# Two-layer graph network: ARMA convolution, relational convolution, normalised residual blocks

A Trainium2 kernel in raw Bass, and a series of changes to it. Each change is traced through the code, then its result is given.

The kernel treats the edges as 200 columns of 128 rows in 25 iterations of two groups of four columns, while a dense lane handles the nodes in chunks. Most stages are software pipelines of depth 3: `overlapped` calls a body with flags `on`, so that body `it` starts item `it`, continues item `it - 1` and finishes item `it - 2`. SP loads and stores, the Pool engine gathers, PE transposes and multiplies into the eight PSUM banks, ACT squares, takes roots and evacuates, and DVE centres, scales, sums segments with a running scan and adds residuals. Most of the pipelines' buffers have slots chosen by the parity of the item or by q. Counting semaphores on each `Norm` and on each stage order the engines, and inside the pipelines the wait values are computed from the item number.

## The inputs

The reference program's inputs, by name, type and shape:

~~~text
x: float32 [100000, 64]
src: int32 [25000]
dst: int32 [25000]
edge_type_8: int32 [25000]
edge_weight: float32 [25000]
L0_gnn_init_weight: float32 [2, 64, 64]
L0_gnn_weight: float32 [1, 2, 64, 64]
L0_gnn_root_weight: float32 [2, 2, 64, 64]
L0_gnn_bias: float32 [2, 2, 1, 64]
L0_gnn_bn_gamma: float32 [64]
L0_gnn_bn_beta: float32 [64]
L0_gnn_bn_mean: float32 [64]
L0_gnn_bn_var: float32 [64]
L1_gnn_weight: float32 [8, 64, 64]
L1_gnn_self_loop_w: float32 [64, 64]
~~~

## The kernel

This version passes the check below. Parts that the changes do not touch are left out, as marked.

~~~python
import concourse.bass as bass
from concourse import mybir
from contextlib import ExitStack
class Norm:
    def __init__(self, sb, sem, name, fp32, rows, tiles, stats, at):
        self.rows, self.tiles = rows, tiles
        self.xc = sb(name + "_xc", [128, 2, tiles, 64], fp32)
        self.sq = sb(name + "_sq", [128, 2, tiles, 64], fp32)
        self.sum = sb(name + "_sum", [128, 2, tiles], fp32)
        self.h = sb(name + "_h", [128, 2, tiles, 64], fp32)
        self.hT = sb(name + "_hT", [128, 2, tiles // 2, 128], fp32)
        self.var, self.inv = [[t[:, at + q * tiles:at + (q + 1) * tiles] for q in range(2)] for t in stats]
        self.total = sem(name + "_total")
        self.centred = sem(name + "_centred")
        self.squared = sem(name + "_squared")
        self.spread = sem(name + "_spread")
        self.hidden = sem(name + "_hidden")
        self.turned = sem(name + "_turned")
        self.taken = sem(name + "_taken")
        self.product = sem(name + "_product")
        self.added = sem(name + "_added")
        self.done = sem(name + "_done")
class Lane:
    def __init__(self, sb, sem, name, fp32, rows, tiles, stats, at, turn_banks, banks1, banks2):
        self.rows, self.tiles = rows, tiles
        self.norm1 = Norm(sb, sem, name + "_n1", fp32, rows, tiles, stats, at)
        self.norm2 = Norm(sb, sem, name + "_n2", fp32, rows, tiles, stats, at + 2 * tiles)
        self.x1 = sb(name + "_x1", [128, 2, tiles, 64], fp32)
        self.turn_banks = turn_banks
        self.norm1.banks, self.norm2.banks = banks1, banks2
def gnn_kernel(nc, x, src, dst, edge_type, edge_weight, init_weight, weight, root_weight, bias,
               bn_gamma, bn_beta, bn_mean, bn_var, rel_weight, self_loop, out):
    fp32, i32 = mybir.dt.float32, mybir.dt.int32
    ALU = mybir.AluOpType
    ACT = mybir.ActivationFunctionType
    AX = mybir.AxisListType
    N, F = x.shape
    E = src.shape[0]
    R = rel_weight.shape[0]
    EPS = 1e-5
    COLS = 200
    EP = E // COLS
    GROUP = 4
    GROUPS = COLS // GROUP
    ITERS = GROUPS // 2
    PAIRS = ITERS // 2
    ROWS = 128 * COLS
    DT = 8
    DP = N // (DT * 2 * GROUPS)
    CHUNK = DT * DP
    NOWHERE = 131071
    assert EP * COLS == E and DP * DT * 2 * GROUPS == N and F == 64 and ITERS % 2 == 1
    ctx = ExitStack()
    with ctx:
        def sb(name, shape, dt):
            return ctx.enter_context(nc.sbuf_tensor(name, shape, dt))
        def sem(name):
            return ctx.enter_context(nc.semaphore(name))
        def dram(name, shape, dt=fp32):
            return nc.dram_tensor(name, shape, dt).ap()
# ... lines 61 to 66 left out
        def by_col(t):
            return t[0:ROWS, :].rearrange("(p j) f -> p j f", j=COLS)
# ... lines 69 to 89 left out
        look = sb("look", [128, 2 * COLS + 1], fp32)
        slot_i = sb("slot_i", [128, COLS], i32)
        dstx_i = sb("dstx_i", [128, COLS], i32)
        dsto_i = sb("dsto_i", [128, COLS], i32)
        patch_i = sb("patch_i", [128, 1], i32)
        patchf = sb("patchf", [128, 1], fp32)
        mask = sb("mask", [128, COLS, R], fp32)
        pair_mask = sb("pair_mask", [128, COLS, R // 2], fp32)
        half_mask = sb("half_mask", [128, COLS, 2], fp32)
        carry_in = sb("carry_in", [128, 128], fp32)
        carry_back = sb("carry_back", [128, 128], fp32)
        diag = sb("diag", [128, 2, 128], fp32)
        srcT = sb("srcT", [COLS // 2, 2, 128], fp32)
# ... lines 103 to 120 left out
        w_loopT = sb("w_loopT", [128, 128], fp32)
        w_rel = sb("w_rel", [128, R // 4, 2 * F], fp32)
        bnv = sb("bnv", [128, 4, F], fp32)
        bvec = sb("bvec", [128, 2, F], fp32)
        bns = sb("bns", [128, F], fp32)
        bn_t = sb("bn_t", [128, F], fp32)
        bias_row = sb("bias_row", [1, DT, F], fp32)
        xr = sb("xr", [128, 4 * GROUP, F], fp32)
        hr = sb("hr", [128, 4 * GROUP, F], fp32)
        cat = sb("cat", [128, 4 * GROUP, 2 * F], fp32)
        ar = sb("ar", [128, 4 * GROUP, F], fp32)
        ur = sb("ur", [128, 4 * GROUP, F], fp32)
        tr = sb("tr", [128, 4 * GROUP, F], fp32)
        state = sb("state", [128, 4 * GROUP, F], fp32)
        idx = sb("idx", [128, 4, GROUP], i32)
        msg = sb("msg", [128, 2, GROUP, F], fp32)
        sbc = sb("sbc", [128, 4, GROUP * 128], fp32)
        past_first = sb("past_first", [128, 2, GROUP * 128], fp32)
        pick = sb("pick", [128, 2, GROUP * 128], fp32)
        found = sb("found", [128, 2, GROUP, COLS], fp32)
        dropped = sb("dropped", [128, 2, GROUP, COLS], fp32)
        catT, reluT = past_first, pick
        spread = sb("spread", [128, 2, GROUP, R // 2, F], fp32)
        spreadT = sb("spreadT", [128, 2, 2, 4 * 128], fp32)
        halves = sb("halves", [128, GROUP, 2, F], fp32)
        patch_row = sb("patch_row", [128, F], fp32)
        patched = sb("patched", [128, F], fp32)
# ... lines 148 to 150 left out
        bank = ctx.enter_context(nc.psum_tensor("bank", [128, 8, 512], fp32))
        EDGE_STATS, DENSE_STATS = 4 * GROUP, 4 * DT
        STATS = EDGE_STATS + DENSE_STATS
# ... lines 154 to 213 left out
        S3_OUT = ((1, 2), (6, 7))
        def turns(par):
            return PAIRS + 1 if par == 0 else PAIRS
        def each_iteration(eng, body):
# ... lines 218 to 220 left out
                body(2 * k, 0, k)
                body(2 * k + 1, 1, k)
            body(2 * PAIRS, 0, PAIRS)
        def overlapped(eng, body, depth):
            def at(i, k=None):
                body(i, i % 2, i // 2, [0 <= i - d < ITERS for d in range(depth)])
            for i in range(4):
                at(i)
            with eng.Fori(2, PAIRS) as k:
                body(2 * k, 0, k, [True] * depth)
                body(2 * k + 1, 1, k, [True] * depth)
            for i in range(2 * PAIRS, ITERS + depth - 1):
                at(i)
        def earlier(it, par, k, by):
            if by == 2:
                return it - 2, par, k - 1
            return it - 1, 1 - par, (k if par == 1 else k - 1)
        def wait_past(eng, s, value):
            if not (isinstance(value, int) and value <= 0):
                eng.wait_ge(s, value)
        def cols(it, q):
            return bass.ds(2 * GROUP * it + GROUP * q, GROUP)
        def slots(par):
            return slice(2 * GROUP * par, 2 * GROUP * par + 2 * GROUP)
        def slot(par, q):
            s = 2 * par + q
            return slice(GROUP * s, GROUP * s + GROUP)
        def wide(ap, n):
            return ap.unsqueeze(2).to_broadcast([ap.shape[0], ap.shape[1], n])
        def dense_rows(t, it):
            return t[bass.ds(2 * CHUNK * it, 2 * CHUNK), :].rearrange(
                "(c p t) f -> p c (t f)", c=2, t=DT)
        @block.sync
        def _(eng):
# ... lines 255 to 260 left out
            for k in range(2):
# ... lines 262 to 266 left out
                eng.dma_start(w_loop[h, h], self_loop).then_inc(weights_in, 16)
                eng.dma_start(bvec[:, k, :], bias[1, k].to_broadcast([128, F])).then_inc(weights_in, 16)
            eng.dma_start(w_next[:, :], weight[0].rearrange("k f o -> (k f) o")).then_inc(weights_in, 16)
            eng.dma_start(b_arma[:, :], bias[0].rearrange("k a o -> (k o) a")).then_inc(weights_in, 16)
# ... lines 271 to 275 left out
            for k, v in enumerate((bn_gamma, bn_beta, bn_mean, bn_var)):
                eng.dma_start(bnv[:, k, :], v.unsqueeze(0).to_broadcast([128, F])).then_inc(weights_in, 16)
            eng.wait_ge(const, 1)
            for k in range(3):
# ... lines 280 to 283 left out
            eng.wait_ge(src_out, 16)
            def store(stage_base, it, par, k, ring, where, done):
                eng.dma_start(by_col(where)[:, bass.ds(2 * GROUP * it, 2 * GROUP), :],
                              ring[:, slots(par), :]).then_inc(done[par], 16)
            def load(it, par, ring, where, s):
                eng.dma_start(ring[:, slots(par), :],
                              by_col(where)[:, bass.ds(2 * GROUP * it, 2 * GROUP), :]).then_inc(s[par], 16)
            def spilling(load_part, *store_parts):
                def body(it, par, k, on):
                    if on[0]:
                        load_part(it, par, k)
                    for d, part in enumerate(store_parts):
                        if on[d + 1]:
                            part(*earlier(it, par, k, d + 1))
                overlapped(eng, body, 1 + len(store_parts))
            def gather_done(stage, par, k):
                for q in range(2):
                    eng.wait_ge(gathered[2 * par + q], 16 * GROUP * (stage * turns(par) + k + 1))
# ... lines 302 to 307 left out
            def store0(it, par, k):
                gather_done(0, par, k)
                store(0, it, par, k, xr, xd_dram, x_spilled)
            spilling(load0, store0)
            def load_dense(base, it, par, k):
                wait_past(eng, dense.norm1.done, base * 2 * ITERS + 2 * it - 2)
                eng.dma_start(dx[0:DP, 2 * par:2 * par + 2, :], dense_rows(x, base * ITERS + it)
                              ).then_inc(dense_in[par], 16)
            def store_dense(base, it, par, k):
                eng.wait_ge(dense.norm2.done, base * 2 * ITERS + 2 * it + 2)
                eng.dma_start(dense_rows(out, base * ITERS + it), dout[0:DP, 2 * par:2 * par + 2, :]
                              ).then_inc(dense_out[par], 16)
            def store1(it, par, k):
                gather_done(1, par, k)
                store(1, it, par, k, xr, xs_dram, x_spilled)
                eng.wait_ge(edge.norm1.hidden, 2 * it + 2)
                store(1, it, par, k, hr, hs_dram, h_spilled)
            def store_sums(stage, it, par, k):
                eng.wait_ge(scanned, stage * COLS + 2 * GROUP * it + 2 * GROUP + 1)
                store(stage, it, par, k, state, table[stage], t_spilled)
            def store1_late(it, par, k):
                store_sums(0, it, par, k)
                store_dense(0, it, par, k)
# ... lines 331 to 333 left out
            def load2(it, par, k):
                wait_past(eng, cat_turned, 2 * it - 2)
                eng.dma_start(cat[:, slots(par), F:2 * F],
                              by_col(hs_dram)[:, bass.ds(2 * GROUP * it, 2 * GROUP), :]).then_inc(h_in[par], 16)
                load_dense(1, it, par, k)
            def store2(it, par, k):
                eng.wait_ge(root_taken, 2 * it + 2)
                store(2, it, par, k, ur, us_dram, u_spilled)
            def store2_late(it, par, k):
                store_sums(1, it, par, k)
                store_dense(1, it, par, k)
# ... lines 345 to 348 left out
            def load3(it, par, k):
                wait_past(eng, x1_made, 2 * it - 2)
                load(it, par, xr, xs_dram, xu_in)
                load(it, par, ur, us_dram, xu_in)
# ... lines 353 to 355 left out
            def load4(it, par, k):
                wait_past(eng, edge.norm1.done, 2 * it - 2)
                load(it, par, xr, xd_dram, xu_in)
                load(it, par, ur, table[1], xu_in)
            def load4_late(it, par, k):
                wait_past(eng, edge.norm2.done, 2 * it - 2)
                load(it, par, tr, table[2], t2_in)
# ... lines 363 to 382 left out
            def await_count(s, value):
                wait_past(eng, s, value)
                eng.sem_inc(pool_passed, 1)
            def place_idx(stage, it, par, q, indices):
                eng.tensor_copy(idx[:, 2 * par + q, :], indices[:, cols(it, q)]).then_inc(idx_set, 1)
                await_count(idx_set, stage * GROUPS + 2 * it + q + 1)
# ... lines 389 to 397 left out
            def gather0(it, par, k):
                await_count(x_spilled[par], 16 * k)
                for q in range(2):
                    gather(0, it, par, q, dstx_i, x, xr)
            each_iteration(eng, gather0)
            def gather1(it, par, k):
                await_count(x_spilled[par], 16 * (turns(par) + k))
                for q in range(2):
                    await_count(edge.norm1.centred, 2 * it + q - 3)
                    gather(1, it, par, q, src_i, x, xr)
# ... lines 408 to 421 left out
            def gather2(it, par, k):
                for q in range(2):
                    await_count(cat_turned, 2 * it + q - 3)
                    gather(2, it, par, q, slot_i, table[0][:, :], cat)
            each_iteration(eng, gather2)
            patch(1)
            def gather3(it, par, k):
                for q in range(2):
                    await_count(summed, 2 * it + q - 3)
                    gather(3, it, par, q, slot_i, table[1][:, :], ar)
# ... lines 432 to 449 left out
        def act_square(eng, norm, q, n):
            eng.wait_ge(norm.centred, n + 1)
            eng.activation(norm.sq[0:norm.rows, q], norm.xc[0:norm.rows, q], ACT.Square
                           ).then_inc(norm.squared, 1)
        def act_roots(eng, norms, lo, hi):
            for norm, n in norms:
                eng.wait_ge(norm.spread, n + 2)
            eng.activation(std[:, lo:hi], var[:, lo:hi], ACT.Sqrt, bias=eps[:, :], scale=1.0 / F
                           ).then_inc(rooted_all, 1)
        def act_take(eng, lane, norm, q, n):
            eng.wait_ge(norm.turned, n + 1)
            pairs = lane.tiles // 2
# ... lines 462 to 466 left out
        def _(eng):
# ... lines 468 to 470 left out
            eng.wait_ge(pool_chain, 2)
            eng.activation(bn_t[:, :], bnv[:, 3, :], ACT.Sqrt, bias=eps[:, :]).then_inc(rooted, 1)
            def node_network(lane, n, on, more, extra, lo, hi):
                if on[0]:
                    for norm, m in extra:
# ... lines 476 to 492 left out
            def body1(it, par, k, on):
                node_network(dense, 2 * it, on, lambda: None, [(edge.norm1, 2 * it)], 0, STATS)
            overlapped(eng, body1, 3)
            def body2(it, par, k, on):
                def turn_cat(q):
                    eng.wait_ge(cat_turned, 2 * it + q + 1)
                    eng.activation(catT[:, q, :], bank[:, 0, :], ACT.Copy).then_inc(cat_taken, 1)
                def relu_arma(q):
                    eng.wait_ge(arma_done, 2 * it + q + 1)
                    eng.activation(reluT[:, q, :], bank[:, 0, :], ACT.Relu, bias=b_arma[:, :]
                                   ).then_inc(arma_relu, 1)
                def take_root(q):
                    if q == 0:
                        wait_past(eng, u_spilled[par], 16 * k)
                    eng.wait_ge(arma_out, 2 * it + 2)
                    eng.activation(ur[:, slot(par, q), :],
                                   bank[:, 1, GROUP * F * q:GROUP * F * (q + 1)]
                                   .rearrange("p (t f) -> p t f", f=F), ACT.Copy).then_inc(root_taken, 1)
                todo = [lambda: turn_cat(0), lambda: relu_arma(0), lambda: turn_cat(1), lambda: relu_arma(1)]
                def more():
                    if todo:
                        todo.pop(0)()
                if on[0]:
# ... lines 516 to 536 left out
            def body4(it, par, k, on):
                if on[0]:
                    for q in range(2):
                        act_square(eng, edge.norm1, q, 2 * GROUPS + 2 * it + q)
                if on[1]:
                    for q in range(2):
                        act_square(eng, edge.norm2, q, 2 * it - 2 + q)
                if on[0] or on[1]:
                    act_roots(eng, ([(edge.norm1, 2 * GROUPS + 2 * it)] if on[0] else [])
                              + ([(edge.norm2, 2 * it - 2)] if on[1] else []), 0, EDGE_STATS)
                for norm, m, yes in ((edge.norm1, 2 * it, on[0]), (edge.norm2, 2 * it - 2, on[1])):
                    for q in range(2):
                        if yes:
                            act_take(eng, edge, norm, q, m + q)
            overlapped(eng, body4, 3)
        def pe_layer(eng, lane, norm, q, n, hidden_n, w, with_bias):
            P = lane.rows
            pairs = lane.tiles // 2
            eng.wait_ge(norm.hidden, hidden_n + 1)
            for a in range(pairs):
                last = nc.tensor.transpose(bank[:, lane.turn_banks[q], 128 * a:128 * a + P],
                                           norm.h[0:P, q, 2 * a:2 * a + 2, :].rearrange("p t f -> p (t f)"),
                                           ident[0:P, 0:P])
            last.then_inc(norm.turned, 1)
            b = norm.banks[q]
            wait_past(eng, norm.done, n - 1)
            if with_bias:
                nc.tensor.matmul(bank[0:P, b, 0:lane.tiles * F], ones[0:1, 0:P],
                                 bias_row[:, 0:lane.tiles, :].rearrange("p t f -> p (t f)"),
                                 start=True, stop=False)
            eng.wait_ge(norm.taken, n + 1)
            for a in range(pairs):
                last = nc.tensor.matmul(bank[0:P, b, 128 * a:128 * a + 128], norm.hT[:, q, a, 0:P], w[:, :],
                                        start=not with_bias, stop=(a == pairs - 1 or not with_bias))
            last.then_inc(norm.product, 1)
        def pe_network(eng, lane, n, hidden_n, on):
            for q in range(2):
                if on[0]:
# ... lines 575 to 579 left out
        def _(eng):
# ... lines 581 to 594 left out
            eng.wait_ge(weights_in, 16 * 22)
            nc.tensor.transpose(bank[:, 3, 0:128], w_loop[:, :], ident[:, :]).then_inc(shown, 1)
            eng.wait_ge(ready0, 3)
            def body0(it, par, k):
                for q in range(2):
                    eng.wait_ge(picked, 2 * it + q + 1)
                    wait_past(eng, matched, 2 * it + q - 1)
                    for t in range(GROUP):
                        last = nc.tensor.matmul(bank[:, 4 * q + t, 0:2 * COLS + 1],
                                                pick[:, q, 128 * t:128 * t + 128], look[:, :],
                                                start=True, stop=True)
                    last.then_inc(looked, 1)
            each_iteration(eng, body0)
            eng.wait_ge(matched, GROUPS)
            eng.wait_ge(weights_ok, 2)
            def body1(it, par, k, on):
                pe_network(eng, dense, 2 * it, 2 * it, on)
            overlapped(eng, body1, 3)
            def carry(stage):
                eng.wait_ge(scanned, (stage + 1) * COLS + 1)
                last_slot = GROUP * 2 - 1
                nc.tensor.matmul(bank[:, 0, 0:F], carry_in[:, :], state[:, last_slot, :],
                                 start=True, stop=True).then_inc(carried, 1)
            carry(0)
            eng.wait_ge(patch_made, 1)
            def body2(it, par, k, on):
                for q in range(2):
# ... lines 622 to 624 left out
                    eng.wait_ge(h_in[par], 16 * (k + 1))
                    eng.wait_ge(gathered[s], 16 * GROUP * (2 * turns(par) + k + 1))
                    wait_past(eng, arma_relu, 2 * it + q)
                    for t in range(GROUP):
                        last = nc.tensor.transpose(bank[:, 0, 128 * t:128 * t + 128],
                                                   cat[:, GROUP * s + t, :], ident[:, :])
                    last.then_inc(cat_turned, 1)
                    wait_past(eng, root_taken, 2 * it)
                    nc.tensor.matmul(bank[:, 1, GROUP * F * q:GROUP * F * (q + 1)], ones[0:1, :],
                                     bias_row[:, 0:GROUP, :].rearrange("p t f -> p (t f)"),
                                     start=True, stop=False)
                    eng.wait_ge(cat_taken, 2 * it + q + 1)
                    nc.tensor.matmul(bank[:, 0, :], w_arma[:, :], catT[:, q, :],
                                     start=True, stop=True).then_inc(arma_done, 1)
                    for t in range(GROUP):
                        at = F * (GROUP * q + t)
                        nc.tensor.matmul(bank[:, 1, at:at + F], catT[:, q, 128 * t:128 * t + 128],
                                         w_root[:, F:128], start=False, stop=(t == GROUP - 1))
                for q in range(2):
                    if not on[0]:
                        continue
                    eng.wait_ge(weighed, GROUPS + 2 * it)
                    eng.wait_ge(arma_relu, 2 * it + q + 1)
                    for t in range(GROUP):
                        at = F * (GROUP * q + t)
                        last = nc.tensor.matmul(bank[:, 2, at:at + F],
                                                reluT[:, q, 128 * t:128 * t + 128], w_next[:, :],
                                                start=True, stop=True)
                    last.then_inc(arma_out, 1)
                pe_network(eng, dense, 2 * ITERS + 2 * it, 2 * ITERS + 2 * it, on)
            overlapped(eng, body2, 3)
            carry(1)
            eng.wait_ge(patch_made, 2)
            def body3(it, par, k, on):
# ... lines 659 to 661 left out
                for q in range(2):
                    eng.wait_ge(spread_done, 2 * it + q + 1)
                    for half in range(2):
                        b = S3_TURN[q][half]
                        wait_past(eng, spread_taken, 4 * it + 2 * q + half - 3)
                        for i in range(4):
                            t, c = 2 * half + i // 2, i % 2
                            last = nc.tensor.transpose(
                                bank[:, b, 128 * i:128 * i + 128],
                                spread[:, q, t, 2 * c:2 * c + 2, :].rearrange("p r f -> p (r f)"), ident[:, :])
                        last.then_inc(spread_turned, 1)
                for q in range(2):
                    wait_past(eng, halved, 2 * it + q - 3)
                    for half in range(2):
                        eng.wait_ge(spread_taken, 4 * it + 2 * q + half + 1)
                        for i in range(4):
                            t, c = 2 * half + i // 2, i % 2
                            last = nc.tensor.matmul(bank[:, S3_OUT[par][q], 128 * t:128 * t + 128],
                                                    spreadT[:, q, half, 128 * i:128 * i + 128], w_rel[:, c, :],
                                                    start=(c == 0), stop=(c == 1))
                    last.then_inc(rel_out, 1)
            overlapped(eng, body3, 3)
            carry(2)
            eng.wait_ge(patch_made, 3)
            def body4(it, par, k, on):
                pe_network(eng, edge, 2 * it, 2 * GROUPS + 2 * it, on)
            overlapped(eng, body4, 3)
        def tiles_of(ap):
            return ap.rearrange("p (t f) -> p t f", f=F)
        def product_of(norm, q):
            return tiles_of(bank[0:norm.rows, norm.banks[q], 0:norm.tiles * F])
        def ln_centre(eng, items, between):
            for norm, q, n, xin in items:
                nc.vector.tensor_reduce(norm.sum[0:norm.rows, q], xin, AX.X, ALU.add).then_inc(norm.total, 1)
                between()
            for norm, q, n, xin in items:
                eng.wait_ge(norm.total, n + 1)
                nc.vector.scalar_tensor_tensor(out=norm.xc[0:norm.rows, q],
                                               in0=wide(norm.sum[0:norm.rows, q], F), scalar=-1.0 / F,
                                               in1=xin, op0=ALU.mult, op1=ALU.add).then_inc(norm.centred, 1)
                between()
        def ln_spread(eng, items, between):
            for norm, q, n, xin in items:
                eng.wait_ge(norm.squared, n + 1)
                nc.vector.tensor_reduce(norm.var[q][0:norm.rows], norm.sq[0:norm.rows, q], AX.X, ALU.add
                                        ).then_inc(norm.spread, 1)
                between()
        def ln_scale(eng, count, lo, hi):
            eng.wait_ge(rooted_all, count + 1)
            nc.vector.reciprocal(inv[:, lo:hi], std[:, lo:hi]).then_inc(scaled_all, 1)
        def ln_hidden(eng, items, count, out_of, between):
            eng.wait_ge(scaled_all, count + 1)
            for norm, q, n, xin in items:
                nc.vector.scalar_tensor_tensor(out=out_of(norm, q), in0=norm.xc[0:norm.rows, q], scalar=0.0,
                                               in1=wide(norm.inv[q][0:norm.rows], F), op0=ALU.max,
                                               op1=ALU.mult).then_inc(norm.hidden, 1)
                between()
        def own_h(norm, q):
            return norm.h[0:norm.rows, q]
        def add_relu(eng, norm, q, n, xin, res, sums):
            got = product_of(norm, q)
            eng.wait_ge(norm.product, n + 1)
            if sums is not None:
                with_sums = cat[:, GROUP * q:GROUP * q + GROUP, 0:F] if norm is edge.norm1 else \
                    cat[:, GROUP * q:GROUP * q + GROUP, F:2 * F]
                nc.vector.tensor_tensor(with_sums, got, sums, ALU.add).then_inc(norm.added, 1)
                got = with_sums
                eng.wait_ge(norm.added, n + 1)
            nc.vector.scalar_tensor_tensor(out=res, in0=got, scalar=0.0, in1=xin,
                                           op0=ALU.max, op1=ALU.add).then_inc(norm.done, 1)
        @block.vector
        def _(eng):
            v = nc.vector
            steps = [0]
            def link(ins):
                steps[0] += 1
                ins.then_inc(prep, 1)
                eng.wait_ge(prep, steps[0])
# ... lines 740 to 756 left out
            link(v.tensor_copy(dstx_i[:, :], tmp[:, :]))
            v.tensor_scalar(src1[:, :], srcf[:, :], 1.0, None, ALU.add).then_inc(ready0, 1)
            eng.wait_ge(shown, 3)
            for c in range(2):
                link(v.tensor_copy(srcT[:, c, :], bank[0:COLS // 2, 4 + c, 0:128]))
            v.tensor_scalar(tmp[:, :], dstf[:, :], first, None, ALU.is_equal).then_inc(ready0, 1)
            eng.wait_ge(ready0, 2)
            link(v.tensor_reduce(patchf[:, :], tmp[:, :], AX.X, ALU.add))
# ... lines 765 to 832 left out
                link(v.scalar_tensor_tensor(out=w_root[h, h], in0=w_rootk[h, 0, :], scalar=0.5, in1=bns[h, :],
                                            op0=ALU.mult, op1=ALU.mult))
            link(v.tensor_tensor(bn_t[:, :], bvec[:, 0, :], bvec[:, 1, :], ALU.add))
            link(v.scalar_tensor_tensor(out=bn_t[:, :], in0=bn_t[:, :], scalar=0.5, in1=bnv[:, 2, :],
                                        op0=ALU.mult, op1=ALU.subtract))
            link(v.tensor_tensor(bn_t[:, :], bn_t[:, :], bns[:, :], ALU.mult))
            link(v.tensor_tensor(bias_row[:, :, :], bn_t[0:1, None, :].to_broadcast([1, DT, F]),
                                 bnv[0:1, 1:2, :].to_broadcast([1, DT, F]), ALU.add))
            eng.wait_ge(shown, 6)
            v.tensor_copy(w_loopT[:, :], bank[:, 3, 0:128]).then_inc(weights_ok, 1)
            def body0(it, par, k, on):
                if on[0]:
                    eng.wait_ge(bc_in[par], 16 * (k + 1))
                    for q in range(2):
                        wait_past(eng, looked, 2 * it + q - 1)
                        v.tensor_scalar(past_first[:, q, :], sbc[:, 2 * par + q, :], first, None, ALU.is_ge
                                        ).then_inc(below, 1)
                    for q in range(2):
                        eng.wait_ge(below, 2 * it + q + 1)
                        v.scalar_tensor_tensor(out=pick[:, q, :], in0=sbc[:, 2 * par + q, :],
                                               scalar=nextf[:, :], in1=past_first[:, q, :],
                                               op0=ALU.is_lt, op1=ALU.mult).then_inc(picked, 1)
                if not on[1]:
                    return
                it, par, k = earlier(it, par, k, 1)
                for q in range(2):
                    eng.wait_ge(looked, 2 * it + q + 1)
                    wait_past(eng, matched, 2 * it + q - 1)
                    for t in range(GROUP):
                        j = bass.ds(2 * GROUP * it + GROUP * q + t, 1)
                        v.scalar_tensor_tensor(out=found[:, q, t, :], in0=bank[:, 4 * q + t, 0:COLS],
                                               scalar=src1[:, j], in1=count1[:, :], op0=ALU.is_equal,
                                               op1=ALU.mult, accum_out=place[:, j]).then_inc(placed, 1)
                    for t in range(GROUP):
                        j = bass.ds(2 * GROUP * it + GROUP * q + t, 1)
                        eng.wait_ge(placed, 2 * GROUP * it + GROUP * q + t + 1)
                        v.scalar_tensor_tensor(out=dropped[:, q, t, :], in0=found[:, q, t, :], scalar=0.0,
                                               in1=bank[:, 4 * q + t, COLS:2 * COLS], op0=ALU.is_gt,
                                               op1=ALU.mult, accum_out=dinv_src[:, j])
                    v.tensor_copy(block_base[:, cols(it, q)], bank[:, 4 * q:4 * q + 4, 2 * COLS]
                                  ).then_inc(matched, 1)
            overlapped(eng, body0, 2)
            eng.wait_ge(matched, GROUPS)
            link(v.tensor_tensor(norm[:, :], norm[:, :], dinv_src[:, :], ALU.mult))
            link(v.tensor_scalar(eq[:, :], place[:, :], 0.0, None, ALU.is_gt))
            link(v.tensor_tensor(tmp[:, :], block_base[:, :], place[:, :], ALU.add))
            link(v.scalar_tensor_tensor(out=tmp[:, :], in0=tmp[:, :], scalar=float(-1 - ROWS), in1=eq[:, :],
                                        op0=ALU.add, op1=ALU.mult))
            v.tensor_scalar(slot_i[:, :], tmp[:, :], float(ROWS), None, ALU.add).then_inc(weights_ok, 1)
            def scan_steps(stage, it, par, k):
                count = [0]
                def step():
                    i = count[0]
                    if i == 2 * GROUP:
                        return
                    count[0] += 1
                    at = 2 * GROUP * par + i
                    j = 2 * GROUP * it + i
                    if i == 0:
                        wait_past(eng, t_spilled[par], 16 * (stage * turns(par) + k))
                    eng.wait_ge(scanned, stage * COLS + j + 1)
                    v.scalar_tensor_tensor(out=state[:, at, :], in0=state[:, (at - 1) % (4 * GROUP), :],
                                           scalar=same[:, bass.ds(j, 1)], in1=msg[:, i // GROUP, i % GROUP, :],
                                           op0=ALU.mult, op1=ALU.add).then_inc(scanned, 1)
                return step
            def finish(step):
                for _ in range(2 * GROUP):
                    step()
            def nothing():
                pass
            def dense_x(par, q):
                return tiles_of(dx[0:DP, 2 * par + q, :])
            def dense_stage(base, it, par, k, on, extra, count, lo, out_of, between):
                n = base * 2 * ITERS + 2 * it
                items1, items2 = [], []
                if on[2]:
                    wait_past(eng, dense_out[par], 16 * (base * turns(par) + k - 1))
                    for q in range(2):
                        add_relu(eng, dense.norm2, q, n - 4 + q, dense.x1[0:DP, q],
                                 tiles_of(dout[0:DP, 2 * par + q, :]), None)
                        between()
                if on[0]:
                    eng.wait_ge(dense_in[par], 16 * (base * turns(par) + k + 1))
                    items1 = extra + [(dense.norm1, q, n + q, dense_x(par, q)) for q in range(2)]
                    ln_centre(eng, items1, between)
                if on[1]:
                    if on[2]:
                        eng.wait_ge(dense.norm2.done, n - 2)
                    for q in range(2):
                        add_relu(eng, dense.norm1, q, n - 2 + q, dense_x(1 - par, q), dense.x1[0:DP, q], None)
                        between()
                    eng.wait_ge(dense.norm1.done, n)
                    items2 = [(dense.norm2, q, n - 2 + q, dense.x1[0:DP, q]) for q in range(2)]
                    ln_centre(eng, items2, between)
                ln_spread(eng, items1 + items2, between)
                if on[0] or on[1]:
                    ln_scale(eng, count, lo, STATS)
                    between()
                    ln_hidden(eng, [i for i in items1 + items2 if i[0].rows == DP]
                              + [i for i in items1 if i[0].rows != DP], count, out_of, between)
            def body1(it, par, k, on):
                step = scan_steps(0, *earlier(it, par, k, 1)) if on[1] else nothing
                extra = []
                if on[0]:
                    wait_past(eng, h_spilled[par], 16 * k)
                    for q in range(2):
                        eng.wait_ge(gathered[2 * par + q], 16 * GROUP * (turns(par) + k + 1))
                    extra = [(edge.norm1, q, 2 * it + q, xr[:, slot(par, q), :]) for q in range(2)]
                if on[1]:
                    eng.wait_ge(weighed, 2 * it)
                dense_stage(0, it, par, k, on, extra, it, 0,
                            lambda norm, q: hr[:, slot(par, q), :] if norm is edge.norm1 else own_h(norm, q),
# ... lines 945 to 947 left out
                if on[0]:
                    wait_past(eng, scanned, 2 * GROUP * it + 1)
                    for q in range(2):
                        eng.wait_ge(edge.norm1.hidden, 2 * it + q + 1)
                        v.tensor_tensor(msg[:, q], hr[:, slot(par, q), :], wide(norm[:, cols(it, q)], F),
                                        ALU.mult).then_inc(weighed, 1)
            v.memset(state[:, 4 * GROUP - 1, :], 0.0).then_inc(scanned, 1)
            overlapped(eng, body1, 3)
            BODIES = ITERS + 1
            def patch(stage):
                eng.wait_ge(carried, stage + 1)
                eng.wait_ge(patch_in, 16 * (stage + 1))
                v.tensor_tensor(patched[:, :], bank[:, 0, 0:F], patch_row[:, :], ALU.add
                                ).then_inc(patch_made, 1)
            patch(0)
            def body2(it, par, k, on):
                step = nothing
                if on[1]:
                    step = scan_steps(1, *earlier(it, par, k, 1))
                    eng.wait_ge(scanned, COLS + 2 * GROUP * it - 2 * GROUP + 1)
                    for q in range(2):
                        eng.wait_ge(arma_out, 2 * it)
                        z = tiles_of(bank[:, 2, GROUP * F * q:GROUP * F * (q + 1)])
                        v.tensor_tensor(msg[:, q], z, wide(norm[:, cols(it - 1, q)], F), ALU.mult
                                        ).then_inc(weighed, 1)
                    eng.wait_ge(weighed, GROUPS + 2 * it)
                dense_stage(1, it, par, k, on, [], BODIES + it, EDGE_STATS, own_h, step)
                if on[1]:
                    finish(step)
            overlapped(eng, body2, 3)
            patch(1)
            def body3(it, par, k, on):
                step = scan_steps(2, *earlier(it, par, k, 2)) if on[2] else nothing
                if on[2]:
                    eng.wait_ge(scanned, 2 * COLS + 2 * GROUP * it - 4 * GROUP + 1)
                    for q in range(2):
                        n = 2 * it - 4 + q
                        eng.wait_ge(rel_out, n + 1)
                        v.tensor_tensor(halves[:, :, :, :],
                                        bank[:, S3_OUT[par][q], :].rearrange("p (t r f) -> p t r f", t=GROUP, r=2),
                                        half_mask[:, cols(it - 2, q), :].unsqueeze(3)
                                        .to_broadcast([128, GROUP, 2, F]), ALU.mult).then_inc(halved, 1)
                        eng.wait_ge(halved, n + 1)
                        v.tensor_tensor(msg[:, q], halves[:, :, 0, :], halves[:, :, 1, :], ALU.add
                                        ).then_inc(weighed, 1)
                        eng.wait_ge(weighed, 2 * GROUPS + n + 1)
                items = []
                if on[0]:
                    eng.wait_ge(xu_in[par], 32 * (k + 1))
                    for q in range(2):
                        eng.wait_ge(gathered[2 * par + q], 16 * GROUP * (3 * turns(par) + k + 1))
                        v.tensor_tensor(edge.norm2.sq[:, q], ar[:, slot(par, q), :], ur[:, slot(par, q), :],
                                        ALU.add).then_inc(summed, 1)
                        step()
                    for q in range(2):
# ... lines 1003 to 1010 left out
                def typed(q):
                    v.tensor_tensor(spread[:, q],
                                    edge.norm1.h[:, q, :, None, :].to_broadcast([128, GROUP, R // 2, F]),
                                    pair_mask[:, cols(it - 1, q), :].unsqueeze(3)
                                    .to_broadcast([128, GROUP, R // 2, F]), ALU.mult).then_inc(spread_done, 1)
                if on[1]:
                    wait_past(eng, spread_turned, 4 * it - 4)
# ... lines 1018 to 1023 left out
                if on[0]:
# ... lines 1025 to 1027 left out
                    ln_hidden(eng, items, 2 * BODIES + it, own_h, step)
                    eng.wait_ge(edge.norm1.hidden, GROUPS + 2 * it + 2)
                if on[2]:
                    finish(step)
            overlapped(eng, body3, 3)
            patch(2)
            def body4(it, par, k, on):
                n = 2 * it
                items1, items2 = [], []
                if on[2]:
                    eng.wait_ge(t2_in[par], 16 * k)
                    for q in range(2):
                        s = 2 * par + q
                        wait_past(eng, scattered[s], 16 * GROUP * (k - 1))
                        add_relu(eng, edge.norm2, q, n - 4 + q, edge.x1[:, q], eout[:, slot(par, q), :],
                                 tr[:, slot(par, q), :])
                if on[0]:
                    eng.wait_ge(xu_in[par], 32 * turns(par) + 32 * (k + 1))
                    items1 = [(edge.norm1, q, 2 * GROUPS + n + q, xr[:, slot(par, q), :]) for q in range(2)]
                    ln_centre(eng, items1, nothing)
                if on[1]:
                    if on[2]:
                        eng.wait_ge(edge.norm2.done, n - 2)
                    for q in range(2):
                        add_relu(eng, edge.norm1, q, n - 2 + q, xr[:, slot(1 - par, q), :], edge.x1[:, q],
                                 ur[:, slot(1 - par, q), :])
                    eng.wait_ge(edge.norm1.done, n)
                    items2 = [(edge.norm2, q, n - 2 + q, edge.x1[:, q]) for q in range(2)]
                    ln_centre(eng, items2, nothing)
                ln_spread(eng, items1 + items2, nothing)
                if on[0] or on[1]:
                    count = 2 * BODIES + ITERS + it
                    ln_scale(eng, count, 0, EDGE_STATS)
                    ln_hidden(eng, items1 + items2, count, own_h, nothing)
            overlapped(eng, body4, 3)
PREP_DIAG = 15
PREP_TAIL = 15 + 2 + 2 + 5 + 5 + 24
PREP_DEG = PREP_TAIL + 4
PREP_BACK = PREP_DEG + 6 + 24
_INS = ['x', 'src', 'dst', 'edge_type_8', 'edge_weight', 'L0_gnn_init_weight', 'L0_gnn_weight',
        'L0_gnn_root_weight', 'L0_gnn_bias', 'L0_gnn_bn_gamma', 'L0_gnn_bn_beta', 'L0_gnn_bn_mean',
        'L0_gnn_bn_var', 'L1_gnn_weight', 'L1_gnn_self_loop_w']
def kernel(**inputs):
# ... lines 1071 to 1076 left out
    for name in _INS:
        a = _np.ascontiguousarray(inputs[name])
        arrays[f"in_{name}"] = a
        args.append(nc.dram_tensor(f"in_{name}", a.shape, _mybir.dt.from_np(a.dtype), kind="ExternalInput").ap())
    shape = tuple(inputs['x'].shape)
    out = nc.dram_tensor("out_x", shape, _mybir.dt.float32, kind="ExternalOutput").ap()
# ... lines 1083 to 1086 left out
~~~

## The check

Each version is built for the chip and then run in the instruction-level simulator with its race detector on. The run must end, and the outputs must be finite and agree with the reference within bounds. A version can fail by a data race (a PSUM bank conflict among them), a semaphore race, a deadlock, NaN or inf, wrong values, a read of memory that it has not written, or a refusal by the build. The simulator fills memory that was never written with NaN and refuses most reads of bytes that still belong to an earlier tile.

## Change 1, to the kernel above

This one passes the check and is taken as given; a later change starts from it.

~~~diff
--- before.py
+++ after.py
@@ -25,7 +25,7 @@
         self.rows, self.tiles = rows, tiles
         self.norm1 = Norm(sb, sem, name + "_n1", fp32, rows, tiles, stats, at)
         self.norm2 = Norm(sb, sem, name + "_n2", fp32, rows, tiles, stats, at + 2 * tiles)
-        self.x1 = sb(name + "_x1", [128, 2, tiles, 64], fp32)
+        self.x1 = sb(name + "_x1", [128, 4, tiles, 64], fp32)
         self.turn_banks = turn_banks
         self.norm1.banks, self.norm2.banks = banks1, banks2
 def gnn_kernel(nc, x, src, dst, edge_type, edge_weight, init_weight, weight, root_weight, bias,
@@ -1034,26 +1034,25 @@
             def body4(it, par, k, on):
                 n = 2 * it
                 items1, items2 = [], []
-                if on[2]:
-                    eng.wait_ge(t2_in[par], 16 * k)
-                    for q in range(2):
-                        s = 2 * par + q
-                        wait_past(eng, scattered[s], 16 * GROUP * (k - 1))
-                        add_relu(eng, edge.norm2, q, n - 4 + q, edge.x1[:, q], eout[:, slot(par, q), :],
-                                 tr[:, slot(par, q), :])
                 if on[0]:
                     eng.wait_ge(xu_in[par], 32 * turns(par) + 32 * (k + 1))
                     items1 = [(edge.norm1, q, 2 * GROUPS + n + q, xr[:, slot(par, q), :]) for q in range(2)]
                     ln_centre(eng, items1, nothing)
                 if on[1]:
-                    if on[2]:
-                        eng.wait_ge(edge.norm2.done, n - 2)
-                    for q in range(2):
-                        add_relu(eng, edge.norm1, q, n - 2 + q, xr[:, slot(1 - par, q), :], edge.x1[:, q],
+                    for q in range(2):
+                        add_relu(eng, edge.norm1, q, n - 2 + q, xr[:, slot(1 - par, q), :],
+                                 edge.x1[:, 2 * (1 - par) + q],
                                  ur[:, slot(1 - par, q), :])
                     eng.wait_ge(edge.norm1.done, n)
-                    items2 = [(edge.norm2, q, n - 2 + q, edge.x1[:, q]) for q in range(2)]
+                    items2 = [(edge.norm2, q, n - 2 + q, edge.x1[:, 2 * (1 - par) + q]) for q in range(2)]
                     ln_centre(eng, items2, nothing)
+                if on[2]:
+                    eng.wait_ge(t2_in[par], 16 * k)
+                    for q in range(2):
+                        s = 2 * par + q
+                        wait_past(eng, scattered[s], 16 * GROUP * (k - 1))
+                        add_relu(eng, edge.norm2, q, n - 4 + q, edge.x1[:, 2 * par + q], eout[:, slot(par, q), :],
+                                 tr[:, slot(par, q), :])
                 ln_spread(eng, items1 + items2, nothing)
                 if on[0] or on[1]:
                     count = 2 * BODIES + ITERS + it
~~~

## Change 2, to the kernel above

~~~diff
--- before.py
+++ after.py
@@ -224,9 +224,9 @@
         def overlapped(eng, body, depth):
             def at(i, k=None):
                 body(i, i % 2, i // 2, [0 <= i - d < ITERS for d in range(depth)])
-            for i in range(4):
-                at(i)
-            with eng.Fori(2, PAIRS) as k:
+            at(0)
+            at(1)
+            with eng.Fori(1, PAIRS) as k:
                 body(2 * k, 0, k, [True] * depth)
                 body(2 * k + 1, 1, k, [True] * depth)
             for i in range(2 * PAIRS, ITERS + depth - 1):
@@ -504,9 +504,9 @@
                 def take_root(q):
                     if q == 0:
                         wait_past(eng, u_spilled[par], 16 * k)
-                    eng.wait_ge(arma_out, 2 * it + 2)
+                    eng.wait_ge(arma_out, 2 * it + q + 1)
                     eng.activation(ur[:, slot(par, q), :],
-                                   bank[:, 1, GROUP * F * q:GROUP * F * (q + 1)]
+                                   bank[:, edge.norm1.banks[q], 0:GROUP * F]
                                    .rearrange("p (t f) -> p t f", f=F), ACT.Copy).then_inc(root_taken, 1)
                 todo = [lambda: turn_cat(0), lambda: relu_arma(0), lambda: turn_cat(1), lambda: relu_arma(1)]
                 def more():
@@ -629,25 +629,25 @@
                         last = nc.tensor.transpose(bank[:, 0, 128 * t:128 * t + 128],
                                                    cat[:, GROUP * s + t, :], ident[:, :])
                     last.then_inc(cat_turned, 1)
-                    wait_past(eng, root_taken, 2 * it)
-                    nc.tensor.matmul(bank[:, 1, GROUP * F * q:GROUP * F * (q + 1)], ones[0:1, :],
+                    b = edge.norm1.banks[q]
+                    wait_past(eng, weighed, GROUPS + 2 * it + q - 1)
+                    wait_past(eng, root_taken, 2 * it + q - 1)
+                    nc.tensor.matmul(bank[:, b, 0:GROUP * F], ones[0:1, :],
                                      bias_row[:, 0:GROUP, :].rearrange("p t f -> p (t f)"),
                                      start=True, stop=False)
                     eng.wait_ge(cat_taken, 2 * it + q + 1)
                     nc.tensor.matmul(bank[:, 0, :], w_arma[:, :], catT[:, q, :],
                                      start=True, stop=True).then_inc(arma_done, 1)
                     for t in range(GROUP):
-                        at = F * (GROUP * q + t)
-                        nc.tensor.matmul(bank[:, 1, at:at + F], catT[:, q, 128 * t:128 * t + 128],
+                        nc.tensor.matmul(bank[:, b, F * t:F * t + F], catT[:, q, 128 * t:128 * t + 128],
                                          w_root[:, F:128], start=False, stop=(t == GROUP - 1))
                 for q in range(2):
                     if not on[0]:
                         continue
-                    eng.wait_ge(weighed, GROUPS + 2 * it)
+                    b = edge.norm1.banks[q]
                     eng.wait_ge(arma_relu, 2 * it + q + 1)
                     for t in range(GROUP):
-                        at = F * (GROUP * q + t)
-                        last = nc.tensor.matmul(bank[:, 2, at:at + F],
+                        last = nc.tensor.matmul(bank[:, b, GROUP * F + F * t:GROUP * F + F * t + F],
                                                 reluT[:, q, 128 * t:128 * t + 128], w_next[:, :],
                                                 start=True, stop=True)
                     last.then_inc(arma_out, 1)
@@ -722,10 +722,8 @@
             got = product_of(norm, q)
             eng.wait_ge(norm.product, n + 1)
             if sums is not None:
-                with_sums = cat[:, GROUP * q:GROUP * q + GROUP, 0:F] if norm is edge.norm1 else \
-                    cat[:, GROUP * q:GROUP * q + GROUP, F:2 * F]
-                nc.vector.tensor_tensor(with_sums, got, sums, ALU.add).then_inc(norm.added, 1)
-                got = with_sums
+                nc.vector.tensor_tensor(norm.sq[:, q], got, sums, ALU.add).then_inc(norm.added, 1)
+                got = norm.sq[:, q]
                 eng.wait_ge(norm.added, n + 1)
             nc.vector.scalar_tensor_tensor(out=res, in0=got, scalar=0.0, in1=xin,
                                            op0=ALU.max, op1=ALU.add).then_inc(norm.done, 1)
@@ -966,8 +964,8 @@
                     step = scan_steps(1, *earlier(it, par, k, 1))
                     eng.wait_ge(scanned, COLS + 2 * GROUP * it - 2 * GROUP + 1)
                     for q in range(2):
-                        eng.wait_ge(arma_out, 2 * it)
-                        z = tiles_of(bank[:, 2, GROUP * F * q:GROUP * F * (q + 1)])
+                        eng.wait_ge(arma_out, 2 * it - 2 + q + 1)
+                        z = tiles_of(bank[:, edge.norm1.banks[q], GROUP * F:2 * GROUP * F])
                         v.tensor_tensor(msg[:, q], z, wide(norm[:, cols(it - 1, q)], F), ALU.mult
                                         ).then_inc(weighed, 1)
                     eng.wait_ge(weighed, GROUPS + 2 * it)
~~~

The change starts the `overlapped` loop at pair one, moves the ARMA root and next products into `edge.norm1.banks[q]` with per-`q` waits, and holds `add_relu`'s sum in `norm.sq`. Two things are to be checked: whether each shared bank is rewritten only after `take_root` and the `msg` multiply have read it, and whether `act_square` and `add_relu` use `norm.sq[:, q]` at separate, ordered times.

PE's `body2` now puts both products for one q into `bank[:, b]`, with `b = edge.norm1.banks[q]`: root in columns 0 to 255, next in 256 to 511. Ahead of the bias matmul it waits for `weighed` at `GROUPS + 2 * it + q - 1` and `root_taken` at `2 * it + q - 1`, the counts of item `it - 1`'s multiply and copy. The rewrite follows both readers.

For item i, `take_root` waits for `u_spilled[par]` when q is 0 and for `arma_out` at 2i + q + 1. The `msg` multiply in DVE's body i + 1 waits for `arma_out` at `2 * it - 2 + q + 1`, again 2i + q + 1. One PE increment releases both, and ACT and DVE read bank b on 128 partitions unordered. The Trainium skill, "PSUM — Partial Sum Buffer", calls this a collision, reads against reads and disjoint columns included.

In `body4`, `ln_centre` on `items1` releases `act_square` into `edge.norm1.sq[:, q]`, and `add_relu` for item `it - 1` writes there with no wait on `norm.squared` in between. This second fault is met later, since `body2` precedes `body4`.

Verdict: it fails with a data race.

Result: the version failed with a data race.

~~~text
PsumBankConflict: PSUM bank conflict (core 0): Activation READ(bank) and the earlier DVE READ(bank) both use PSUM bank 1, partitions 0-31, and nothing orders them: the earlier instruction is DVE instruction #1656 and engine Activation is only synchronized with DVE instructions through #1655. Two engines may not access one 2048-byte PSUM bank within the same 32-partition quadrant at the same time, reads included and whether or not their bytes overlap (here partitions 0-127 on DVE and 0-127 on Activation): the bank is one single-ported RAM per partition and the hardware does not arbitrate. On trn2 the NEFF runs to completion and NRT reports TRAINIUM_NC_ERROR_TYPE_PSUM_COLLISION (NRT_EXEC_COMPLETED_WITH_ERR, code 1004), a colliding read can return corrupted data and a colliding Activation or DVE write is mostly dropped; measured for every pairing of a PE write, an Activation read or write and a DVE read or write in one block, clean across quadrants and across banks. Order the two with a semaphore wait, or put them on different banks. (neuron-cc's scheduler fences such pairs, in a pass concourse does not run; Tile serializes the accesses to each PSUM bank.)
[cut]
~~~

## Change 3, on top of change 1

This one passes the check and is taken as given; later changes start from it.

~~~diff
--- before.py
+++ after.py
@@ -30,7 +30,7 @@
         self.norm1.banks, self.norm2.banks = banks1, banks2
 def gnn_kernel(nc, x, src, dst, edge_type, edge_weight, init_weight, weight, root_weight, bias,
                bn_gamma, bn_beta, bn_mean, bn_var, rel_weight, self_loop, out):
-    fp32, i32 = mybir.dt.float32, mybir.dt.int32
+    fp32, bf16, i32 = mybir.dt.float32, mybir.dt.bfloat16, mybir.dt.int32
     ALU = mybir.AluOpType
     ACT = mybir.ActivationFunctionType
     AX = mybir.AxisListType
@@ -93,7 +93,6 @@
         dsto_i = sb("dsto_i", [128, COLS], i32)
         patch_i = sb("patch_i", [128, 1], i32)
         patchf = sb("patchf", [128, 1], fp32)
-        mask = sb("mask", [128, COLS, R], fp32)
         pair_mask = sb("pair_mask", [128, COLS, R // 2], fp32)
         half_mask = sb("half_mask", [128, COLS, 2], fp32)
         carry_in = sb("carry_in", [128, 128], fp32)
@@ -124,7 +123,10 @@
         bvec = sb("bvec", [128, 2, F], fp32)
         bns = sb("bns", [128, F], fp32)
         bn_t = sb("bn_t", [128, F], fp32)
-        bias_row = sb("bias_row", [1, DT, F], fp32)
+        bias_part = sb("bias_part", [128, 3, F], bf16)
+        bias_rest = sb("bias_rest", [128, 3, F], fp32)
+        bias_row = sb("bias_row", [3, DT, F], bf16)
+        ones3 = sb("ones3", [3, 128], bf16)
         xr = sb("xr", [128, 4 * GROUP, F], fp32)
         hr = sb("hr", [128, 4 * GROUP, F], fp32)
         cat = sb("cat", [128, 4 * GROUP, 2 * F], fp32)
@@ -138,6 +140,7 @@
         past_first = sb("past_first", [128, 2, GROUP * 128], fp32)
         pick = sb("pick", [128, 2, GROUP * 128], fp32)
         found = sb("found", [128, 2, GROUP, COLS], fp32)
+        mask = found.rearrange("p q t j -> p (q t j)").rearrange("p (j r) -> p j r", r=R)
         dropped = sb("dropped", [128, 2, GROUP, COLS], fp32)
         catT, reluT = past_first, pick
         spread = sb("spread", [128, 2, GROUP, R // 2, F], fp32)
@@ -561,7 +564,7 @@
             b = norm.banks[q]
             wait_past(eng, norm.done, n - 1)
             if with_bias:
-                nc.tensor.matmul(bank[0:P, b, 0:lane.tiles * F], ones[0:1, 0:P],
+                nc.tensor.matmul(bank[0:P, b, 0:lane.tiles * F], ones3[:, 0:P],
                                  bias_row[:, 0:lane.tiles, :].rearrange("p t f -> p (t f)"),
                                  start=True, stop=False)
             eng.wait_ge(norm.taken, n + 1)
@@ -630,7 +633,7 @@
                                                    cat[:, GROUP * s + t, :], ident[:, :])
                     last.then_inc(cat_turned, 1)
                     wait_past(eng, root_taken, 2 * it)
-                    nc.tensor.matmul(bank[:, 1, GROUP * F * q:GROUP * F * (q + 1)], ones[0:1, :],
+                    nc.tensor.matmul(bank[:, 1, GROUP * F * q:GROUP * F * (q + 1)], ones3[:, :],
                                      bias_row[:, 0:GROUP, :].rearrange("p t f -> p (t f)"),
                                      start=True, stop=False)
                     eng.wait_ge(cat_taken, 2 * it + q + 1)
@@ -836,8 +839,18 @@
             link(v.scalar_tensor_tensor(out=bn_t[:, :], in0=bn_t[:, :], scalar=0.5, in1=bnv[:, 2, :],
                                         op0=ALU.mult, op1=ALU.subtract))
             link(v.tensor_tensor(bn_t[:, :], bn_t[:, :], bns[:, :], ALU.mult))
-            link(v.tensor_tensor(bias_row[:, :, :], bn_t[0:1, None, :].to_broadcast([1, DT, F]),
-                                 bnv[0:1, 1:2, :].to_broadcast([1, DT, F]), ALU.add))
+            link(v.tensor_tensor(bias_rest[:, 0, :], bn_t[:, :], bnv[:, 1, :], ALU.add))
+            for c in range(3):
+                link(v.tensor_copy(bias_part[:, c, :], bias_rest[:, c, :]))
+                if c < 2:
+                    link(v.tensor_tensor(bias_rest[:, c + 1, :], bias_rest[:, c, :], bias_part[:, c, :],
+                                         ALU.subtract))
+            link(v.tensor_scalar(bn_t[:, :], bias_part[:, 0, :], ident[:, 0:1], None, ALU.mult))
+            for c in range(1, 3):
+                link(v.scalar_tensor_tensor(out=bn_t[:, :], in0=bias_part[:, c, :], scalar=ident[:, c:c + 1],
+                                            in1=bn_t[:, :], op0=ALU.mult, op1=ALU.add))
+            link(v.tensor_copy(bias_row[:, :, :], bn_t[0:3, None, :].to_broadcast([3, DT, F])))
+            link(v.tensor_copy(ones3[:, :], ones[0:3, :]))
             eng.wait_ge(shown, 6)
             v.tensor_copy(w_loopT[:, :], bank[:, 3, 0:128]).then_inc(weights_ok, 1)
             def body0(it, par, k, on):
@@ -905,25 +918,24 @@
             def dense_stage(base, it, par, k, on, extra, count, lo, out_of, between):
                 n = base * 2 * ITERS + 2 * it
                 items1, items2 = [], []
-                if on[2]:
-                    wait_past(eng, dense_out[par], 16 * (base * turns(par) + k - 1))
-                    for q in range(2):
-                        add_relu(eng, dense.norm2, q, n - 4 + q, dense.x1[0:DP, q],
-                                 tiles_of(dout[0:DP, 2 * par + q, :]), None)
-                        between()
                 if on[0]:
                     eng.wait_ge(dense_in[par], 16 * (base * turns(par) + k + 1))
                     items1 = extra + [(dense.norm1, q, n + q, dense_x(par, q)) for q in range(2)]
                     ln_centre(eng, items1, between)
                 if on[1]:
-                    if on[2]:
-                        eng.wait_ge(dense.norm2.done, n - 2)
-                    for q in range(2):
-                        add_relu(eng, dense.norm1, q, n - 2 + q, dense_x(1 - par, q), dense.x1[0:DP, q], None)
+                    for q in range(2):
+                        add_relu(eng, dense.norm1, q, n - 2 + q, dense_x(1 - par, q),
+                                 dense.x1[0:DP, 2 * (1 - par) + q], None)
                         between()
                     eng.wait_ge(dense.norm1.done, n)
-                    items2 = [(dense.norm2, q, n - 2 + q, dense.x1[0:DP, q]) for q in range(2)]
+                    items2 = [(dense.norm2, q, n - 2 + q, dense.x1[0:DP, 2 * (1 - par) + q]) for q in range(2)]
                     ln_centre(eng, items2, between)
+                if on[2]:
+                    wait_past(eng, dense_out[par], 16 * (base * turns(par) + k - 1))
+                    for q in range(2):
+                        add_relu(eng, dense.norm2, q, n - 4 + q, dense.x1[0:DP, 2 * par + q],
+                                 tiles_of(dout[0:DP, 2 * par + q, :]), None)
+                        between()
                 ln_spread(eng, items1 + items2, between)
                 if on[0] or on[1]:
                     ln_scale(eng, count, lo, STATS)
~~~

## Change 4, on top of change 3

~~~diff
--- before.py
+++ after.py
@@ -918,6 +918,12 @@
             def dense_stage(base, it, par, k, on, extra, count, lo, out_of, between):
                 n = base * 2 * ITERS + 2 * it
                 items1, items2 = [], []
+                if on[2]:
+                    wait_past(eng, dense_out[par], 16 * (base * turns(par) + k - 1))
+                    for q in range(2):
+                        add_relu(eng, dense.norm2, q, n - 4 + q, dense.x1[0:DP, q],
+                                 tiles_of(dout[0:DP, 2 * par + q, :]), None)
+                        between()
                 if on[0]:
                     eng.wait_ge(dense_in[par], 16 * (base * turns(par) + k + 1))
                     items1 = extra + [(dense.norm1, q, n + q, dense_x(par, q)) for q in range(2)]
~~~

The change adds, at the head of `dense_stage`, an `on[2]` block that calls `add_relu` for `dense.norm2` with `dense.x1[0:DP, q]`, and leaves the later `on[2]` block in place. Two things are to be checked: whether `dense.norm2.done` rises exactly twice per item, as its waiters count it, and whether every `dout` slot that `store_dense` sends was computed from that item's `dense.x1` slot.

`add_relu` ends with `.then_inc(norm.done, 1)`, and both `on[2]` blocks call it for `dense.norm2` with q = 0 and 1. One body therefore raises `dense.norm2.done` four times for one item. `store_dense` waits in base 0 for `2 * it + 2`, two per item. In body 2 the head block brings the count to 2 and the later block to 4.

For item 0 the head block reads `dense.x1` slots 0 and 1, which are its own, and writes `dout` slots 0 and 1. Count 2 releases SP's `store_dense`, a DMA that reads those slots. The later block of body 2 writes them again. Its guard, `16 * (base * turns(par) + k - 1)` with base 0 and k = 1, is 0, so `wait_past` emits no wait, while `dense_out[0]` reaches 16 only when that store ends. The second write races with the DMA's read.

Body 3 holds further faults: item 1's store needs 4, already reached in body 2, and the head block reads slots 0 and 1 although item 1 is in 2 and 3. Body 2 comes first.

Verdict: it fails with a data race.

Result: the version failed with a data race.

~~~text
RaceCondition: Single-core race (core 0)
WRITE(dout) without proper synchronization with prior op READ(dout) that updates dense_out0 to 16, but this WRITE only waited on dense_out0 >= 0. The prior op is SDMA packets on HWDGE queue of SP (qSPDynamicHW) engines 0,1,2,3,4 (#89 on engine 0).
Prior Instruction I-186 :  SP DMACopy wait:S[dense_n2_done]>=2 out=[dt.float32@out_x_set:[[512, 125], [64000, 2], [1, 512]]] in=[dt.float32@dout_set:[[2048, 125], [512, 2], [1, 512]]] queue=qSPDynamicHW mode=Copy oob_is_err=True cce_op=AluOpType.bypass single_packet=False ant_dge_precooked=True  update:S[dense_out0]+=16
[cut]
~~~

## Change 5, on top of change 3

~~~diff
--- before.py
+++ after.py
@@ -1046,25 +1046,26 @@
             def body4(it, par, k, on):
                 n = 2 * it
                 items1, items2 = [], []
+                if on[2]:
+                    eng.wait_ge(t2_in[par], 16 * k)
+                    for q in range(2):
+                        s = 2 * par + q
+                        wait_past(eng, scattered[s], 16 * GROUP * (k - 1))
+                        add_relu(eng, edge.norm2, q, n - 4 + q, edge.x1[:, q], eout[:, slot(par, q), :],
+                                 tr[:, slot(par, q), :])
                 if on[0]:
                     eng.wait_ge(xu_in[par], 32 * turns(par) + 32 * (k + 1))
                     items1 = [(edge.norm1, q, 2 * GROUPS + n + q, xr[:, slot(par, q), :]) for q in range(2)]
                     ln_centre(eng, items1, nothing)
                 if on[1]:
-                    for q in range(2):
-                        add_relu(eng, edge.norm1, q, n - 2 + q, xr[:, slot(1 - par, q), :],
-                                 edge.x1[:, 2 * (1 - par) + q],
+                    if on[2]:
+                        eng.wait_ge(edge.norm2.done, n - 2)
+                    for q in range(2):
+                        add_relu(eng, edge.norm1, q, n - 2 + q, xr[:, slot(1 - par, q), :], edge.x1[:, q],
                                  ur[:, slot(1 - par, q), :])
                     eng.wait_ge(edge.norm1.done, n)
-                    items2 = [(edge.norm2, q, n - 2 + q, edge.x1[:, 2 * (1 - par) + q]) for q in range(2)]
+                    items2 = [(edge.norm2, q, n - 2 + q, edge.x1[:, q]) for q in range(2)]
                     ln_centre(eng, items2, nothing)
-                if on[2]:
-                    eng.wait_ge(t2_in[par], 16 * k)
-                    for q in range(2):
-                        s = 2 * par + q
-                        wait_past(eng, scattered[s], 16 * GROUP * (k - 1))
-                        add_relu(eng, edge.norm2, q, n - 4 + q, edge.x1[:, 2 * par + q], eout[:, slot(par, q), :],
-                                 tr[:, slot(par, q), :])
                 ln_spread(eng, items1 + items2, nothing)
                 if on[0] or on[1]:
                     count = 2 * BODIES + ITERS + it
~~~

The change moves `body4`'s `edge.norm2` `add_relu` block back to its head, indexes `edge.x1` by `q` alone, and restores the wait on `edge.norm2.done` at `n - 2`. Two things are to be checked: whether `edge.x1[:, q]` is rewritten only after the `edge.norm2` `add_relu` has read it, and whether the head block's waits can all be met before the rest of that body runs.

`edge.x1[:, q]` receives item i in body i + 1 from the `edge.norm1` `add_relu`. `ln_centre` reads it in that body, and the head block reads it in body i + 2. In body `it` the head block finishes item it - 2 and raises `edge.norm2.done` to 2(it - 2) + 2 = 2it - 2, which is `n - 2`. The next writer, item it - 1, stands behind `eng.wait_ge(edge.norm2.done, n - 2)`. At `it = 1` `body4` has written no earlier item. Each rewrite follows the read.

The head block waits for `t2_in[par]` at `16 * k`, the `tr` load of item it - 2. `load4_late` for that item waits for `edge.norm2.done` at 2it - 6, reached in body it - 2. `scattered[s]` at `16 * GROUP * (k - 1)` covers item it - 4, whose `eout` was written in body it - 2. `edge.norm2.product` up to 2it - 2 comes from `pe_layer`, which waits for `hidden` from body it - 1, for `taken`, and for `done` at no more than 2it - 4, reached by body it - 1's head. None depends on the rest of body `it`.

Verdict: it passes the check.

Result: the version passed the check.
